# A change to a kernel

A Trainium2 kernel in Tile for eight cores. Each change is traced through the code before it is run; then its result is given, and at the end why.

## The inputs

From the reference program:

~~~python
kernel_name = 'mk_conv_preact_d2_conv_nhwc256_r2_291665'
_drawn_inputs = setup_float32
def setup_float32(seed: int=0):
    np.random.seed(seed)
    _w = jnp.asarray
    def _rec_inputs():
        import jax
        import jax.numpy as jnp
        _gk = jax.random.key(0)
        x = 7.22e-05 + 1 * jax.random.normal(jax.random.fold_in(_gk, 1), (32, 32, 32, 128), jnp.float32)
        return x
    x = _rec_inputs()
    def _L0_conv_setup():
        import jax, jax.numpy as jnp
        import numpy as np
        B, V, H, CIN, S = (32, 32, 32, 128, 128)
        key = jax.random.key(0)
        k1, k2 = jax.random.split(key)
        x = jax.random.normal(k1, (B, V, H, CIN), dtype=jnp.float32)
        accumulators = jax.random.uniform(k2, (V, H, CIN, S), dtype=jnp.float32, minval=0.1, maxval=1.1)
        return {'x': x, 'accumulators': accumulators}
    _L0_conv_all = _L0_conv_setup()
    _L0_conv_in = {k: v for k, v in _L0_conv_all.items() if k in ('accumulators',)}
    del _L0_conv_all
    def _L1_conv_setup():
        import jax, jax.numpy as jnp
        import numpy as np
        NEG_SLOPE = 0.01
        LN_EPS = 1e-05
        L2_EPS = 1e-12
        key = jax.random.key(0)
        ks = jax.random.split(key, 8)
        B, T, N, C = (16, 32, 32, 128)
        local_feat = jax.random.normal(ks[0], (B, T, N, C), dtype=jnp.float32)
        global_feat = jax.random.normal(ks[1], (B, C), dtype=jnp.float32)
        pos = jax.random.normal(ks[2], (B, T * N, 3), dtype=jnp.float32)
        adj_w = jax.random.normal(ks[3], (C, C), dtype=jnp.float32) * (1.0 / np.sqrt(C))
        affine_w = jax.random.normal(ks[4], (C, C), dtype=jnp.float32) * np.sqrt(2.0 / C)
        affine_b = jnp.zeros((C,), dtype=jnp.float32)
        ln_g = jnp.ones((C,), dtype=jnp.float32)
        ln_b = jnp.zeros((C,), dtype=jnp.float32)
        return {'local_feat': local_feat, 'global_feat': global_feat, 'pos': pos, 'adj_w': adj_w, 'affine_w': affine_w, 'affine_b': affine_b, 'ln_g': ln_g, 'ln_b': ln_b}
    _L1_conv_all = _L1_conv_setup()
    _L1_conv_in = {k: v for k, v in _L1_conv_all.items() if k in ('global_feat', 'pos', 'adj_w', 'affine_w', 'affine_b', 'ln_g', 'ln_b')}
    del _L1_conv_all
    return {'x': x, 'L0_conv_accumulators': _L0_conv_in['accumulators'], 'L1_conv_global_feat': _L1_conv_in['global_feat'], 'L1_conv_pos': _L1_conv_in['pos'], 'L1_conv_adj_w': _L1_conv_in['adj_w'], 'L1_conv_affine_w': _L1_conv_in['affine_w'], 'L1_conv_affine_b': _L1_conv_in['affine_b'], 'L1_conv_ln_g': _L1_conv_in['ln_g'], 'L1_conv_ln_b': _L1_conv_in['ln_b']}
def setup_float32(seed=0):
    import zlib
    import numpy as np
    out = dict(_drawn_inputs(seed))
    spreads = {'L1_conv_affine_b': (0.0, 0.1), 'L1_conv_ln_g': (1.0, 0.2), 'L1_conv_ln_b': (0.0, 0.1)}
    factors = {}
    for name, (base, spread) in spreads.items():
        noise = np.random.default_rng([zlib.crc32(name.encode()), seed]).standard_normal(out[name].shape)
        drawn = base * np.exp(spread * noise) if base else spread * noise
        out[name] = jnp.asarray(drawn.astype(out[name].dtype))
    for name, factor in factors.items():
        out[name] = (out[name] * factor).astype(out[name].dtype)
    return out
def setup_inputs():
    return {k: jnp.asarray(v).astype(jnp.bfloat16) for k, v in setup_float32(0).items()}
~~~

## The kernel

This version passes the check below.

~~~python
import numpy as np
from concourse import mybir
import concourse.bass as bass
from concourse.libnrt import PhysicalAddress
from concourse.replica_groups import get_dma_mask_from_physical, logical_to_physical_core_id
BF = mybir.dt.bfloat16
F = mybir.dt.float32
ALU = mybir.AluOpType
ACT = mybir.ActivationFunctionType
AX = mybir.AxisListType
ENG = mybir.EngineType
G8 = [list(range(8))]
LN2 = 0.6931471805599453
def input_shard_spec():
    a = ("core_a", "core_b", "hbm")
    return {
        "x": (None, a, None, None),
        "L0_conv_accumulators": (a, None, None, None),
    }
def kernel(tc, ins, outs):
    nc = tc.nc
    x_d = ins["x"][:, :, :, :]
    acc_d = ins["L0_conv_accumulators"][:, :, :, :]
    out_d = outs[0][:, :, :, :].rearrange("b h w c -> (b h w) c")
    pid = nc.sync.partition_id()
    nc.scalar.preload_act_table_set("natural_log_exp_and_others")
    from contextlib import ExitStack
    es = ExitStack()
    with es:
        const = es.enter_context(tc.sbuf_pool(name="const", bufs=1))
        main = es.enter_context(tc.sbuf_pool(name="main", bufs=1))
        work = es.enter_context(tc.sbuf_pool(name="work", bufs=2))
        epool = es.enter_context(tc.sbuf_pool(name="epool", bufs=4))
        xt = main.tile([128, 32, 128], BF, name="xt")
        xv = x_d.rearrange("b v h c -> (b v) h c")
        for k in range(4):
            nc.sync.dma_start(out=xt[:, 8 * k:8 * k + 8, :], in_=xv[:, 8 * k:8 * k + 8, :])
        accv = acc_d.rearrange("v (q two) (k j) s -> (two k) v q (j s)", two=2, j=2)
        acc = [main.tile([128, 4, 4, 256], BF, name="acc%d" % i) for i in range(4)]
        W = const.tile([128, 128], BF, name="W")
        Aw = const.tile([128, 128], BF, name="Aw")
        vecs = const.tile([128, 3, 128], BF, name="vecs")
        nc.scalar.dma_start(out=W[:], in_=ins["L1_conv_adj_w"][:, :])
        nc.scalar.dma_start(out=Aw[:], in_=ins["L1_conv_affine_w"][:, :])
        for i, n in enumerate(("L1_conv_affine_b", "L1_conv_ln_g", "L1_conv_ln_b")):
            nc.scalar.dma_start(out=vecs[:, i, :], in_=ins[n][:].partition_broadcast(128))
        for i in range(4):
            for v in range(4):
                nc.sync.dma_start(out=acc[i][:, v], in_=accv[:, v, 4 * i:4 * i + 4])
        ident = const.tile([128, 128], BF, name="ident")
        nc.gpsimd.memset(ident[:], 0.0)
        nc.gpsimd.affine_select(out=ident[:], in_=ident[:], compare_op=ALU.not_equal, fill=1.0, base=0,
                                pattern=[[-1, 128]], channel_multiplier=1)
        def block_ones(t, cols, step_p, step_c, width, val):
            nc.gpsimd.memset(t, val)
            nc.gpsimd.affine_select(out=t, in_=t, compare_op=ALU.is_ge, fill=0.0, base=0,
                                    pattern=[[-step_c, cols]], channel_multiplier=step_p)
            nc.gpsimd.affine_select(out=t, in_=t, compare_op=ALU.is_ge, fill=0.0, base=width - 1,
                                    pattern=[[step_c, cols]], channel_multiplier=-step_p)
        bsel = const.tile([128, 32], BF, name="bsel")
        block_ones(bsel[:], 32, 1, 4, 4, 2.0 ** -12)
        bselT = const.tile([32, 128], F, name="bselT")
        nc.gpsimd.memset(bselT[:], 1.0)
        nc.gpsimd.affine_select(out=bselT[:], in_=bselT[:], compare_op=ALU.is_ge, fill=0.0, base=0,
                                pattern=[[1, 128]], channel_multiplier=-4)
        nc.gpsimd.affine_select(out=bselT[:], in_=bselT[:], compare_op=ALU.is_ge, fill=0.0, base=3,
                                pattern=[[-1, 128]], channel_multiplier=4)
        gavg = const.tile([128, 32, 4], F, name="gavg")
        nc.gpsimd.memset(gavg[:], 0.25)
        nc.gpsimd.affine_select(out=gavg[:], in_=gavg[:], compare_op=ALU.is_ge, fill=0.0, base=0,
                                pattern=[[-4, 32], [0, 4]], channel_multiplier=1)
        nc.gpsimd.affine_select(out=gavg[:], in_=gavg[:], compare_op=ALU.is_ge, fill=0.0, base=3,
                                pattern=[[4, 32], [0, 4]], channel_multiplier=-1)
        ones = const.tile([128, 1], BF, name="ones")
        nc.gpsimd.memset(ones[:], 1.0)
        rnb = const.tile([128, 1], F, name="rnb")
        nc.gpsimd.memset(rnb[:], 20 * LN2)
        sb_ = const.tile([128, 1], F, name="sb_")
        nc.gpsimd.memset(sb_[:], -12 * LN2)
        esel = const.tile([128, 32, 64], BF, name="esel")
        nc.gpsimd.tensor_copy(esel[:], ident[:, 0:32].rearrange("p (h o) -> p h o", o=1).broadcast_to([128, 32, 64]))
        e_t = [main.tile([128, 4, 4, 33], BF, name="e%d" % i) for i in range(3)]
        for t in e_t:
            nc.gpsimd.memset(t[:, :, :, 32:33], 1.0)
        rhs2 = const.tile([128, 256], BF, name="rhs2")
        bcB = const.tile([128, 2, 128], BF, name="bcB")
        hs = [main.tile([128, 8, 129], BF, name="hs%d" % i) for i in range(2)]
        for t in hs:
            nc.gpsimd.memset(t[:, :, 128:129], 1.0)
        ps0 = tc.psum_pool(name="ps0", bufs=1)
        with ps0 as ps:
            awt = ps.tile([128, 128], BF, name="awt")
            nc.tensor.transpose(awt[:], Aw[:], ident[:])
            am = const.tile([128, 1], F, name="am")
            nc.vector.tensor_reduce(am[:], awt[:], axis=AX.X, op=ALU.add)
            nc.vector.tensor_scalar(am[:], am[:], 1.0 / 128, None, op0=ALU.mult)
            nc.vector.tensor_scalar(rhs2[:, 0:128], awt[:], am[:], None, op0=ALU.subtract)
            nc.vector.tensor_copy(rhs2[:, 128:256], W[:])
            bm = const.tile([128, 1], F, name="bm")
            nc.vector.tensor_reduce(bm[:], vecs[:, 0, :], axis=AX.X, op=ALU.add)
            nc.vector.tensor_scalar(bm[:], bm[:], 1.0 / 128, None, op0=ALU.mult)
            for i in range(2):
                nc.vector.tensor_scalar(bcB[:, i, :], vecs[:, 0, :], bm[:], None, op0=ALU.subtract)
            x2 = main.tile([128, 32, 128], BF, name="x2")
            s1 = ps.tile([32, 2, 128], F, name="s1")
            s2 = ps.tile([32, 2, 128], F, name="s2")
            xm = main.tile([128, 32, 32], BF, name="xm")
            xm1 = main.tile([128, 32, 32, 2], BF, name="xm1")
            for k in range(4):
                xk = xt[:, 8 * k:8 * k + 8, :]
                x2k = x2[:, 8 * k:8 * k + 8, :]
                nc.vector.tensor_tensor(x2k, xk, xk, op=ALU.mult)
                for h in range(8):
                    f = dict(start=(k == 0 and h == 0), stop=(k == 3 and h == 7), skip_group_check=True)
                    nc.tensor.matmul(s1[:, 0], lhsT=bsel[:], rhs=xt[:, 8 * k + h], **f)
                for h in range(8):
                    f = dict(start=(k == 0 and h == 0), stop=(k == 3 and h == 7), skip_group_check=True)
                    nc.tensor.matmul(s2[:, 0], lhsT=bsel[:], rhs=x2[:, 8 * k + h], **f)
            st = const.tile([32, 64], F, name="st")
            nc.vector.tensor_reduce(st[:, 0:32], s1[:, 0].rearrange("b (g i) -> b g i", i=4), axis=AX.X, op=ALU.add)
            nc.vector.tensor_reduce(st[:, 32:64], s2[:, 0].rearrange("b (g i) -> b g i", i=4), axis=AX.X, op=ALU.add)
            sg = const.tile([32, 8, 64], F, name="sg")
            with tc.collective(replica_groups=G8, shared_outs=[sg[:]], sems=1) as cc:
                inc = cc.remote_dma_broadcast_einops(sg[:], st[:], remote_sem=cc.sems[0], repeat="R p f -> S p R f")
                cc.wait_inc(cc.sems[0], inc, acquire=[sg[:]])
            for k in range(2):
                xk = xt[:, 16 * k:16 * k + 16, :].rearrange("p h (g i) -> p (h g) i", i=4)
                xmk = xm1[:, 16 * k:16 * k + 16].rearrange("p h g i -> p (h g) i")
                nc.vector.tensor_tensor(xmk, xk[:, :, 0:2], xk[:, :, 2:4], op=ALU.max)
                nc.vector.tensor_tensor(xm[:, 16 * k:16 * k + 16].rearrange("p h g -> p (h g)"), xmk[:, :, 0], xmk[:, :, 1], op=ALU.max)
            mv = const.tile([32, 64], F, name="mv")
            nc.vector.tensor_reduce(mv[:], sg.rearrange("b r f -> b f r"), axis=AX.X, op=ALU.add)
            ss = const.tile([32, 64], F, name="ss")
            tmp = const.tile([32, 32], F, name="tmp")
            nc.vector.tensor_tensor(tmp[:], mv[:, 0:32], mv[:, 0:32], op=ALU.mult)
            nc.vector.tensor_tensor(tmp[:], mv[:, 32:64], tmp[:], op=ALU.subtract)
            nc.vector.tensor_scalar(tmp[:], tmp[:], 0.0, 1e-5, op0=ALU.max, op1=ALU.add)
            nc.scalar.activation(tmp[:], tmp[:], ACT.Ln)
            nc.scalar.activation(ss[:, 0:32], tmp[:], ACT.Exp, scale=-0.5)
            nc.vector.scalar_tensor_tensor(ss[:, 32:64], mv[:, 0:32], -1.0, ss[:, 0:32], op0=ALU.mult, op1=ALU.mult)
            sse = ps.tile([128, 64], F, name="sse")
            nc.tensor.matmul(sse[:], lhsT=bselT[:], rhs=ss[:], start=True, stop=True)
            ssc = const.tile([128, 2, 32], BF, name="ssc")
            nc.vector.tensor_copy(ssc[:], sse.rearrange("p (t g) -> p t g", t=2))
            ssx = const.tile([128, 2, 128], BF, name="ssx")
            nc.vector.tensor_copy(ssx.rearrange("p t (g i) -> p (t g) i", i=4),
                                  ssc.rearrange("p t (g i) -> p (t g) i", i=1).broadcast_to([128, 64, 4]))
            nc.vector.tensor_tensor(xm[:], xm[:], ssc[:, 0:1, :].broadcast_to([128, 32, 32]), op=ALU.mult)
            nc.vector.tensor_tensor(xm[:], xm[:], ssc[:, 1:2, :].broadcast_to([128, 32, 32]), op=ALU.add)
            mx = const.tile([128, 128], BF, name="mx")
            nc.gpsimd.memset(mx[:, 32:128], 0.0)
            nc.vector.tensor_reduce(mx[:, 0:32], xm[:], axis=AX.X, op=ALU.max)
            mtp = ps.tile([128, 128], BF, name="mtp")
            nc.tensor.transpose(mtp[:], mx[:], ident[:])
            mT = const.tile([128, 128], BF, name="mT")
            mTn = const.tile([128, 2, 128], BF, name="mTn")
            nc.vector.tensor_copy(mT[:], mtp[:])
            for j in range(2):
                nc.vector.tensor_scalar(mTn[:, j, :], mtp[:], -1.0, None, op0=ALU.mult)
        xs = x2
        Y = main.tile([128, 4, 8, 128], BF, name="Y")
        x1 = [main.tile([128, 8, 128], BF, name="x1_%d" % i) for i in range(4)]
        bst = main.tile([128, 4, 4, 6], F, name="bst")
        def bn(b, ch):
            nc.vector.bn_stats(bst[:, b, ch, :], Y[:, ch].rearrange("p r (b f) -> p r b f", b=4)[:, :, b, :])
        with tc.collective(replica_groups=G8, shared_outs=[Y[:]], sems=4) as cc, \
                tc.psum_pool(name="psL0", bufs=2, reuse_waits="tile") as ps:
            def l0_exp(u):
                ch, u2 = divmod(u, 2)
                if u2 == 0:
                    sl = slice(8 * ch, 8 * ch + 8)
                    nc.vector.tensor_tensor(xs[:, sl, :], xt[:, sl, :], ssx[:, 0:1, :].broadcast_to([128, 8, 128]), op=ALU.mult)
                    nc.vector.tensor_tensor(xs[:, sl, :], xs[:, sl, :], ssx[:, 1:2, :].broadcast_to([128, 8, 128]), op=ALU.add)
                et = e_t[u % 3]
                yp = ps.tile([128, 2, 2, 128], F, name="yp")
                for q in range(2):
                    h0 = 4 * u + 2 * q
                    nc.tensor.matmul(yp[:, q], lhsT=esel[:, h0:h0 + 2, :].rearrange("p h k -> p (h k)"), rhs=mTn[:],
                                     start=(q == 0), stop=False, skip_group_check=True)
                    for j in range(2):
                        nc.tensor.matmul(yp[:, q, j], lhsT=xs[:, h0:h0 + 2, :].rearrange("p h (k j) -> p j (h k)", j=2)[:, j],
                                         rhs=ident[:], start=False, stop=True, skip_group_check=True)
                nc.scalar.activation(et.rearrange("p a v b -> p a b v")[:, :, 0:32, :],
                                     yp.rearrange("p q j (b v) -> p (q j) b v", v=4), ACT.Exp)
            def l0_out(u):
                ch, u2 = divmod(u, 2)
                et = e_t[u % 3]
                pt = ps.tile([128, 2, 512], F, name="pt")
                for q in range(2):
                    for v in range(4):
                        sl0 = (4 * q + v) * 33
                        for j in range(2):
                            for ab in range(2):
                                nc.tensor.matmul(pt[:, ab, sl0:sl0 + 33],
                                                 lhsT=acc[ch][64 * ab:64 * ab + 64, v, 2 * u2 + q, 128 * j:128 * j + 128],
                                                 rhs=et[64 * ab:64 * ab + 64, 2 * q + j, v, :],
                                                 start=(j == 0), stop=(j == 1), skip_group_check=True)
                R = ps.tile([128, 4, 128], F, name="R")
                for hh in range(4):
                    h = 4 * u + hh
                    nc.tensor.matmul(R[:, hh], lhsT=xt[:, h, :], rhs=ident[:], start=(hh == 0), stop=False, skip_group_check=True)
                    nc.tensor.matmul(R[:, hh], lhsT=esel[:, h, 0:1].broadcast_to([128, 128]), rhs=mT[:], start=False, stop=True, skip_group_check=True)
                L = work.tile([128, 4, 4, 33], F, name="L")
                nc.scalar.activation(L.rearrange("p (q a) v b -> p a q (v b)", a=2), pt[:, :, 0:264].rearrange("p a (q f) -> p a q f", q=2), ACT.Ln)
                T = work.tile([128, 4, 4, 32], F, name="T")
                nc.gpsimd.tensor_tensor(T.rearrange("p h v b -> p (h v) b"), L.rearrange("p h v b -> p (h v) b")[:, :, 0:32],
                                        L.rearrange("p h v b -> p (h v) b")[:, :, 32:33].broadcast_to([128, 16, 32]), op=ALU.subtract)
                xo = x1[ch].rearrange("p s (b v j) -> p j v (s b)", b=4, v=4)[:, 4 * u2:4 * u2 + 4]
                nc.vector.tensor_tensor(xo, T[:], R.rearrange("p h (b v) -> p h v b", v=4), op=ALU.add)
                if u2 == 1:
                    inc = cc.remote_dma_broadcast_einops(Y[:, ch], x1[ch][:], remote_sem=cc.sems[ch], rearrange="R P S F -> S P R F")
                    incs.append(inc)
            incs = []
            with tc.manual_schedule(engines={ENG.PE}):
                l0_exp(0)
                for u in range(8):
                    if u < 7:
                        l0_exp(u + 1)
                    l0_out(u)
            for ch in range(4):
                cc.wait_inc(cc.sems[ch], incs[ch], acquire=[Y[:, ch]])
            for b in range(4):
                for ch in range(4):
                    bn(b, ch)
        gat = [main.tile([128, 8, 512], BF, name="gat%d" % i) for i in range(8)]
        obs = [main.tile([128, 4, 128], BF, name="ob%d" % i) for i in range(8)]
        gm = const.tile([128, 4, 4], F, name="gm")
        m2 = const.tile([128, 4, 2], F, name="m2")
        bag = const.tile([128, 4, 2], F, name="bag")
        nmr = const.tile([128, 4], F, name="nmr")
        with tc.collective(replica_groups=G8, shared_outs=[t[:] for t in gat], sems=8) as cc, \
                tc.psum_pool(name="psS", bufs=3, reuse_waits="tile") as psS, \
                tc.psum_pool(name="psU", bufs=2, reuse_waits="tile") as psU, \
                tc.psum_pool(name="psM", bufs=1, reuse_waits="tile") as psM:
            def gn_finish(b0, b1):
                n = b1 - b0
                for b in range(b0, b1):
                    nc.vector.bn_aggr(bag[:, b], bst[:, b])
                nc.vector.tensor_copy(m2[:, b0:b1, 0], bag[:, b0:b1, 0])
                nc.vector.tensor_tensor(m2[:, b0:b1, 1], bag[:, b0:b1, 0], bag[:, b0:b1, 0], op=ALU.mult)
                nc.vector.tensor_tensor(m2[:, b0:b1, 1], m2[:, b0:b1, 1], bag[:, b0:b1, 1], op=ALU.add)
                gp = psM.tile([128, n, 2], F, name="gp", tag="misc")
                nc.tensor.matmul(gp.rearrange("p b t -> p (b t)"), lhsT=gavg.rearrange("p a b -> p (a b)"),
                                 rhs=m2[:, b0:b1, :].rearrange("p b t -> p (b t)"), start=True, stop=True)
                a = slice(b0, b1)
                nc.vector.tensor_copy(gm[:, a, 0:2], gp[:])
                nc.vector.tensor_tensor(gm[:, a, 2], gm[:, a, 0], gm[:, a, 0], op=ALU.mult)
                nc.vector.tensor_tensor(gm[:, a, 2], gm[:, a, 1], gm[:, a, 2], op=ALU.subtract)
                nc.vector.tensor_scalar(gm[:, a, 2], gm[:, a, 2], 0.0, 1e-5, op0=ALU.max, op1=ALU.add)
                nc.scalar.activation(gm[:, a, 3], gm[:, a, 2], ACT.Ln)
                nc.scalar.activation(gm[:, a, 3], gm[:, a, 3], ACT.Exp, scale=-0.5)
                nc.vector.scalar_tensor_tensor(nmr[:, a], gm[:, a, 0], -1.0, gm[:, a, 3], op0=ALU.mult, op1=ALU.mult)
            st_ = [dict() for _ in range(4)]
            def pro_g(b):
                g = work.tile([128, 4, 8, 32], BF, name="g")
                nc.vector.tensor_scalar(g[:], Y.rearrange("p a r (b f) -> p a r b f", b=4)[:, :, :, b, :],
                                        gm[:, b, 3:4], nmr[:, b:b + 1], op0=ALU.mult, op1=ALU.add)
                gf = g.rearrange("p a r f -> p (a r f)")
                g2 = work.tile([128, 1024], BF, name="g2")
                (nc.vector if b == 0 else nc.gpsimd).tensor_tensor(g2[:], gf, gf, op=ALU.mult)
                q = work.tile([128, 8, 128], BF, name="q")
                st_[b].update(gf=gf, g2=g2, q=q)
            def pro_x(b):
                xc = work.tile([128, 8, 128], BF, name="xc")
                for ch in range(4):
                    nc.gpsimd.tensor_copy(xc.rearrange("p j (r v ch) -> p ch r v j", ch=4, v=4)[:, ch],
                                          Y[:, ch].rearrange("p r (b v j) -> p r b v j", b=4, v=4)[:, :, b])
                st_[b].update(xc=xc)
            def pro_n(b):
                nq = psM.tile([128, 8], F, name="nq", tag="misc")
                g2 = st_[b]["g2"]
                for i in range(8):
                    nc.tensor.matmul(nq[:, i:i + 1], lhsT=g2[:, 128 * i:128 * i + 128], rhs=ones[:], start=True, stop=True, skip_group_check=True)
                rn = work.tile([128, 2, 8], F, name="rn")
                nc.vector.tensor_scalar(rn[:, 0], nq[:], 1e-24, None, op0=ALU.max)
                nc.scalar.activation(rn[:, 0], rn[:, 0], ACT.Ln, scale=2.0 ** 40)
                nc.scalar.activation(rn[:, 0], rn[:, 0], ACT.Exp, scale=-0.5, bias=rnb[:])
                nc.vector.tensor_scalar(rn[:, 1], rn[:, 0], 5.0, None, op0=ALU.mult)
                st_[b].update(rn=rn)
            def pro_hq(b, i2):
                hst, gf, q, rn = hs[b % 2], st_[b]["gf"], st_[b]["q"], st_[b]["rn"]
                hq = psM.tile([128, 2, 256], F, name="hq", tag="misc")
                for k in range(2):
                    i = 2 * i2 + k
                    nc.tensor.matmul(hq[:, k], lhsT=gf[:, 128 * i:128 * i + 128], rhs=rhs2[:], start=True, stop=True, skip_group_check=True)
                nc.vector.tensor_tensor(q[:, 2 * i2:2 * i2 + 2, :], hq[:, :, 128:256],
                                        rn[:, 0, 2 * i2:2 * i2 + 2].rearrange("p (i o) -> p i o", o=1).broadcast_to([128, 2, 128]), op=ALU.mult)
                nc.vector.tensor_tensor(hst[:, 2 * i2:2 * i2 + 2, 0:128], hq[:, :, 0:128], bcB[:], op=ALU.add)
            def pro_q(b):
                q = st_[b]["q"]
                qT = psM.tile([128, 8, 128], BF, name="qT", tag="misc")
                for i in range(8):
                    nc.tensor.transpose(qT[:, i], q[:, i], ident[:])
                qn = work.tile([128, 8, 128], BF, name="qn")
                nc.vector.tensor_copy(qn.rearrange("d j (rv ch) -> d ch rv j", ch=4),
                                      qT.rearrange("d (ch a) (r4 f) -> d ch (a r4 f)", ch=4, r4=4).rearrange("d ch (rv j) -> d ch rv j", j=8))
                st_[b].update(qf=qn.rearrange("d j p -> d (j p)"))
            us, Es = {}, {}
            def core_s(k):
                un, i = divmod(k, 8)
                b, hf = divmod(un, 2)
                S = psS.tile([128, 512], F, name="S")
                nc.tensor.matmul(S[:], lhsT=st_[b]["gf"][:, 128 * i:128 * i + 128], rhs=st_[b]["qf"][:, 512 * hf:512 * hf + 512], start=True, stop=True)
                E = epool.tile([128, 512], BF, name="E")
                nc.scalar.activation(E[:], S[:], ACT.Exp, scale=st_[b]["rn"][:, 1, i:i + 1])
                Es[k] = E
            def core_av(k):
                un, i = divmod(k, 8)
                if i == 0:
                    us[un] = psU.tile([128, 2, 512], F, name="u")
                u, E = us[un], Es.pop(k)
                for jj in range(4):
                    c0 = (jj % 2) * 129
                    nc.tensor.matmul(u[:, jj // 2, c0:c0 + 129], lhsT=E[:, 128 * jj:128 * jj + 128], rhs=hs[(un // 2) % 2][:, i, :],
                                     start=(i == 0 and jj % 2 == 0), stop=(i == 7), skip_group_check=True)
            ts_ = {}
            def post_a(un):
                u = us.pop(un)
                u4 = u[:, :, 0:258].rearrange("p a (c f) -> p a c f", c=2)
                sm = work.tile([128, 3, 4], F, name="sm")
                nc.scalar.activation(sm[:, 0].rearrange("p (a c) -> p a c", a=2), u4[:, :, :, 128], ACT.Square, scale=1e-5 ** 0.5)
                ust = work.tile([128, 4, 6], F, name="ust")
                uag = work.tile([128, 4, 2], F, name="uag")
                for jj in range(4):
                    nc.vector.bn_stats(ust[:, jj], u4[:, jj // 2, jj % 2, 0:128])
                for jj in range(4):
                    nc.vector.bn_aggr(uag[:, jj], ust[:, jj])
                nc.vector.tensor_tensor(sm[:, 1], uag[:, :, 1], sm[:, 0], op=ALU.add)
                nc.scalar.activation(sm[:, 2], sm[:, 1], ACT.Ln, scale=2.0 ** -24)
                nc.scalar.activation(sm[:, 2], sm[:, 2], ACT.Exp, scale=-0.5, bias=sb_[:])
                t = work.tile([128, 4, 128], BF, name="t")
                nc.vector.tensor_tensor(t.rearrange("p (a c) f -> p a c f", a=2), u4[:, :, :, 0:128],
                                        sm[:, 2].rearrange("p (a c o) -> p a c o", a=2, o=1).broadcast_to([128, 2, 2, 128]), op=ALU.mult)
                nc.gpsimd.tensor_tensor(t[:], t[:], vecs[:, 1:2, :].broadcast_to([128, 4, 128]), op=ALU.mult)
                nc.gpsimd.tensor_tensor(t[:], t[:], vecs[:, 2:3, :].broadcast_to([128, 4, 128]), op=ALU.add)
                t2 = work.tile([128, 4, 128], BF, name="t2")
                nc.vector.scalar_tensor_tensor(t2[:], t[:], 0.01, t[:], op0=ALU.mult, op1=ALU.max)
                ts_[un] = t2
            def post_b(un):
                b, hf = divmod(un, 2)
                t2 = ts_.pop(un)
                ym = psM.tile([128, 4, 128], BF, name="ym", tag="misc")
                for jj in range(4):
                    nc.tensor.transpose(ym[:, jj], st_[b]["xc"][:, 4 * hf + jj], ident[:])
                nc.vector.tensor_tensor(obs[un][:], t2[:], ym[:], op=ALU.add)
            def send(un):
                b, hf = divmod(un, 2)
                obf = obs[un].rearrange("p j c -> p (j c)")
                for arm in tc.SwitchCoreId([ENG.Pool], n=128):
                    r = arm.logical % 8
                    root = arm.logical - r
                    d = logical_to_physical_core_id(root, 0)
                    if r == 0:
                        if un == 0:
                            cc.wait_entry_barrier(synchronizes=[t_[:] for t_ in gat])
                        n_inc = sum(bin(get_dma_mask_from_physical(logical_to_physical_core_id(root + k, 0), d)).count("1") for k in range(1, 8))
                        cc.wait_inc(cc.sems[un], n_inc, acquire=[gat[un][:]])
                    else:
                        dst = PhysicalAddress.from_phys(d)
                        cc.remote_dma(gat[un][:, r, :], obf, remote_sem=cc.sems[un], pid=dst.pnc, routing_id=dst.rid,
                                      dma_engine_mask=get_dma_mask_from_physical(arm.pa.phys, d))
                ov = out_d.rearrange("(r b p f) c -> p r b (f c)", r=8, b=4, f=8)[:, :, b, 512 * hf:512 * hf + 512]
                nc.sync.dma_start(out=ov[:, 0], in_=obf, cond=(pid == 0))
                nc.sync.dma_start(out=ov[:, 1:8], in_=gat[un][:, 1:8], cond=(pid == 0))
            inj = {}
            def at(k, f, *a):
                inj.setdefault(k, []).append((f, a))
            for b in range(1, 4):
                o = 16 * (b - 1)
                at(o + 2, pro_g, b)
                at(o + 3, pro_x, b)
                at(o + 5, pro_n, b)
                for i2 in range(4):
                    at(o + 7 + i2, pro_hq, b, i2)
                at(o + 11, pro_q, b)
            for un in range(8):
                o = 8 * (un + 1)
                at(o, post_a, un)
                at(o + 4, post_b, un)
                at(o + 6, send, un)
            with tc.manual_schedule(engines={ENG.PE}):
                gn_finish(0, 1)
                pro_g(0)
                pro_n(0)
                for i2 in range(4):
                    pro_hq(0, i2)
                pro_q(0)
                pro_x(0)
                core_s(0)
                core_s(1)
                gn_finish(1, 4)
                for k in range(64):
                    if k + 2 < 64:
                        core_s(k + 2)
                    for f, a in inj.pop(k, ()):
                        f(*a)
                    core_av(k)
                for k in sorted(inj):
                    for f, a in inj[k]:
                        f(*a)
~~~

## The check

Each version is built for the chip and then run in the instruction-level simulator with its race detector on. The run must end, and the outputs must be finite and agree with the reference within bounds. A version can fail by a data race, a semaphore race, a deadlock, NaN or inf, wrong values, a read of memory that it has not written, or a refusal by the build. The simulator fills memory that was never written with NaN and refuses most reads of bytes that still belong to an earlier tile. Tile gives a tile its slot at its first write; tiles of one tag take their slots in the order in which the code first writes them, while other ready work may be reordered; a deadlock over slots is found when the kernel is built.

## Change 1, to the kernel above

~~~diff
--- before.py
+++ after.py
@@ -40,17 +40,14 @@
         W = const.tile([128, 128], BF, name="W")
         Aw = const.tile([128, 128], BF, name="Aw")
         vecs = const.tile([128, 3, 128], BF, name="vecs")
-        nc.scalar.dma_start(out=W[:], in_=ins["L1_conv_adj_w"][:, :])
-        nc.scalar.dma_start(out=Aw[:], in_=ins["L1_conv_affine_w"][:, :])
+        nc.sync.dma_start(out=W[:], in_=ins["L1_conv_adj_w"][:, :])
+        nc.sync.dma_start(out=Aw[:], in_=ins["L1_conv_affine_w"][:, :])
         for i, n in enumerate(("L1_conv_affine_b", "L1_conv_ln_g", "L1_conv_ln_b")):
-            nc.scalar.dma_start(out=vecs[:, i, :], in_=ins[n][:].partition_broadcast(128))
+            nc.sync.dma_start(out=vecs[:, i, :], in_=ins[n][:].partition_broadcast(128))
+        acc_loads = []
         for i in range(4):
             for v in range(4):
-                nc.sync.dma_start(out=acc[i][:, v], in_=accv[:, v, 4 * i:4 * i + 4])
-        ident = const.tile([128, 128], BF, name="ident")
-        nc.gpsimd.memset(ident[:], 0.0)
-        nc.gpsimd.affine_select(out=ident[:], in_=ident[:], compare_op=ALU.not_equal, fill=1.0, base=0,
-                                pattern=[[-1, 128]], channel_multiplier=1)
+                acc_loads.append(nc.sync.dma_start(out=acc[i][:, v], in_=accv[:, v, 4 * i:4 * i + 4]))
         def block_ones(t, cols, step_p, step_c, width, val):
             nc.gpsimd.memset(t, val)
             nc.gpsimd.affine_select(out=t, in_=t, compare_op=ALU.is_ge, fill=0.0, base=0,
@@ -59,6 +56,10 @@
                                     pattern=[[step_c, cols]], channel_multiplier=-step_p)
         bsel = const.tile([128, 32], BF, name="bsel")
         block_ones(bsel[:], 32, 1, 4, 4, 2.0 ** -12)
+        ident = const.tile([128, 128], BF, name="ident")
+        nc.gpsimd.memset(ident[:], 0.0)
+        nc.gpsimd.affine_select(out=ident[:], in_=ident[:], compare_op=ALU.not_equal, fill=1.0, base=0,
+                                pattern=[[-1, 128]], channel_multiplier=1)
         bselT = const.tile([32, 128], F, name="bselT")
         nc.gpsimd.memset(bselT[:], 1.0)
         nc.gpsimd.affine_select(out=bselT[:], in_=bselT[:], compare_op=ALU.is_ge, fill=0.0, base=0,
@@ -78,7 +79,9 @@
         sb_ = const.tile([128, 1], F, name="sb_")
         nc.gpsimd.memset(sb_[:], -12 * LN2)
         esel = const.tile([128, 32, 64], BF, name="esel")
-        nc.gpsimd.tensor_copy(esel[:], ident[:, 0:32].rearrange("p (h o) -> p h o", o=1).broadcast_to([128, 32, 64]))
+        nid = const.tile([128, 32], BF, name="nid")
+        nc.gpsimd.tensor_scalar(nid[:], ident[:, 0:32], -1.0, None, op0=ALU.mult)
+        nc.gpsimd.tensor_copy(esel[:], nid[:].rearrange("p (h o) -> p h o", o=1).broadcast_to([128, 32, 64]))
         e_t = [main.tile([128, 4, 4, 33], BF, name="e%d" % i) for i in range(3)]
         for t in e_t:
             nc.gpsimd.memset(t[:, :, :, 32:33], 1.0)
@@ -87,21 +90,28 @@
         hs = [main.tile([128, 8, 129], BF, name="hs%d" % i) for i in range(2)]
         for t in hs:
             nc.gpsimd.memset(t[:, :, 128:129], 1.0)
+        zt = const.tile([128, 512], BF, name="zt")
+        nc.vector.memset(zt[:], 0.0)
+        def warm(pool, n, **kw):
+            d = pool.tile([128, 512], F, name="warm", **kw)
+            for _ in range(n):
+                nc.tensor.matmul(d[:], lhsT=zt[:, 0:128], rhs=zt[:], start=True, stop=True, skip_group_check=True)
+        mxs = [const.tile([128, 128], BF, name="mx%d" % i) for i in range(2)]
+        mTs = [const.tile([128, 128], BF, name="mT%d" % i) for i in range(2)]
+        for t in mxs:
+            nc.gpsimd.memset(t[:], 0.0)
+        MR = [slice(0, 8), slice(8, 32)]
+        x2 = main.tile([128, 32, 128], BF, name="x2")
+        xs = x2
+        def xs_scale(ch):
+            sl = slice(8 * ch, 8 * ch + 8)
+            nc.vector.tensor_tensor(xs[:, sl, :], xt[:, sl, :], ssx[:, 0:1, :].broadcast_to([128, 8, 128]), op=ALU.mult)
+        def xs_shift(ch):
+            sl = slice(8 * ch, 8 * ch + 8)
+            nc.vector.tensor_tensor(xs[:, sl, :], xs[:, sl, :], ssx[:, 1:2, :].broadcast_to([128, 8, 128]), op=ALU.add)
         ps0 = tc.psum_pool(name="ps0", bufs=1)
-        with ps0 as ps:
-            awt = ps.tile([128, 128], BF, name="awt")
-            nc.tensor.transpose(awt[:], Aw[:], ident[:])
-            am = const.tile([128, 1], F, name="am")
-            nc.vector.tensor_reduce(am[:], awt[:], axis=AX.X, op=ALU.add)
-            nc.vector.tensor_scalar(am[:], am[:], 1.0 / 128, None, op0=ALU.mult)
-            nc.vector.tensor_scalar(rhs2[:, 0:128], awt[:], am[:], None, op0=ALU.subtract)
-            nc.vector.tensor_copy(rhs2[:, 128:256], W[:])
-            bm = const.tile([128, 1], F, name="bm")
-            nc.vector.tensor_reduce(bm[:], vecs[:, 0, :], axis=AX.X, op=ALU.add)
-            nc.vector.tensor_scalar(bm[:], bm[:], 1.0 / 128, None, op0=ALU.mult)
-            for i in range(2):
-                nc.vector.tensor_scalar(bcB[:, i, :], vecs[:, 0, :], bm[:], None, op0=ALU.subtract)
-            x2 = main.tile([128, 32, 128], BF, name="x2")
+        with ps0 as ps, tc.manual_schedule(engines={ENG.PE, ENG.DVE}):
+            warm(ps, 6)
             s1 = ps.tile([32, 2, 128], F, name="s1")
             s2 = ps.tile([32, 2, 128], F, name="s2")
             xm = main.tile([128, 32, 32], BF, name="xm")
@@ -119,6 +129,7 @@
             st = const.tile([32, 64], F, name="st")
             nc.vector.tensor_reduce(st[:, 0:32], s1[:, 0].rearrange("b (g i) -> b g i", i=4), axis=AX.X, op=ALU.add)
             nc.vector.tensor_reduce(st[:, 32:64], s2[:, 0].rearrange("b (g i) -> b g i", i=4), axis=AX.X, op=ALU.add)
+            warm(ps, 12)
             sg = const.tile([32, 8, 64], F, name="sg")
             with tc.collective(replica_groups=G8, shared_outs=[sg[:]], sems=1) as cc:
                 inc = cc.remote_dma_broadcast_einops(sg[:], st[:], remote_sem=cc.sems[0], repeat="R p f -> S p R f")
@@ -129,7 +140,9 @@
                 nc.vector.tensor_tensor(xmk, xk[:, :, 0:2], xk[:, :, 2:4], op=ALU.max)
                 nc.vector.tensor_tensor(xm[:, 16 * k:16 * k + 16].rearrange("p h g -> p (h g)"), xmk[:, :, 0], xmk[:, :, 1], op=ALU.max)
             mv = const.tile([32, 64], F, name="mv")
-            nc.vector.tensor_reduce(mv[:], sg.rearrange("b r f -> b f r"), axis=AX.X, op=ALU.add)
+            red = nc.vector.tensor_reduce(mv[:], sg.rearrange("b r f -> b f r"), axis=AX.X, op=ALU.add)
+            for d in acc_loads[4:]:
+                tc.add_manual_dep(d.ins, red.ins.name, mybir.DependencyInfo(mybir.DependencyClass.Sync, mybir.DependencyReason.DATA))
             ss = const.tile([32, 64], F, name="ss")
             tmp = const.tile([32, 32], F, name="tmp")
             nc.vector.tensor_tensor(tmp[:], mv[:, 0:32], mv[:, 0:32], op=ALU.mult)
@@ -145,19 +158,23 @@
             ssx = const.tile([128, 2, 128], BF, name="ssx")
             nc.vector.tensor_copy(ssx.rearrange("p t (g i) -> p (t g) i", i=4),
                                   ssc.rearrange("p t (g i) -> p (t g) i", i=1).broadcast_to([128, 64, 4]))
-            nc.vector.tensor_tensor(xm[:], xm[:], ssc[:, 0:1, :].broadcast_to([128, 32, 32]), op=ALU.mult)
-            nc.vector.tensor_tensor(xm[:], xm[:], ssc[:, 1:2, :].broadcast_to([128, 32, 32]), op=ALU.add)
-            mx = const.tile([128, 128], BF, name="mx")
-            nc.gpsimd.memset(mx[:, 32:128], 0.0)
-            nc.vector.tensor_reduce(mx[:, 0:32], xm[:], axis=AX.X, op=ALU.max)
-            mtp = ps.tile([128, 128], BF, name="mtp")
-            nc.tensor.transpose(mtp[:], mx[:], ident[:])
-            mT = const.tile([128, 128], BF, name="mT")
-            mTn = const.tile([128, 2, 128], BF, name="mTn")
-            nc.vector.tensor_copy(mT[:], mtp[:])
-            for j in range(2):
-                nc.vector.tensor_scalar(mTn[:, j, :], mtp[:], -1.0, None, op0=ALU.mult)
-        xs = x2
+            def m_part(i):
+                x_ = xm[:, MR[i], :]
+                n = MR[i].stop - MR[i].start
+                nc.vector.tensor_tensor(x_, x_, ssc[:, 0:1, :].broadcast_to([128, n, 32]), op=ALU.mult)
+                nc.vector.tensor_tensor(x_, x_, ssc[:, 1:2, :].broadcast_to([128, n, 32]), op=ALU.add)
+                nc.vector.tensor_reduce(mxs[i][:, MR[i]], x_, axis=AX.X, op=ALU.max)
+                mtp = ps.tile([128, 128], BF, name="mtp%d" % i)
+                nc.tensor.transpose(mtp[:], mxs[i][:], ident[:])
+                return mtp
+            mtp = m_part(0)
+            xs_scale(0)
+            nc.vector.tensor_copy(mTs[0][:], mtp[:])
+            xs_shift(0)
+            mtp = m_part(1)
+            xs_scale(1)
+            nc.vector.tensor_copy(mTs[1][:], mtp[:])
+            xs_shift(1)
         Y = main.tile([128, 4, 8, 128], BF, name="Y")
         x1 = [main.tile([128, 8, 128], BF, name="x1_%d" % i) for i in range(4)]
         bst = main.tile([128, 4, 4, 6], F, name="bst")
@@ -167,15 +184,14 @@
                 tc.psum_pool(name="psL0", bufs=2, reuse_waits="tile") as ps:
             def l0_exp(u):
                 ch, u2 = divmod(u, 2)
-                if u2 == 0:
-                    sl = slice(8 * ch, 8 * ch + 8)
-                    nc.vector.tensor_tensor(xs[:, sl, :], xt[:, sl, :], ssx[:, 0:1, :].broadcast_to([128, 8, 128]), op=ALU.mult)
-                    nc.vector.tensor_tensor(xs[:, sl, :], xs[:, sl, :], ssx[:, 1:2, :].broadcast_to([128, 8, 128]), op=ALU.add)
+                if u2 == 0 and ch > 1:
+                    xs_scale(ch)
+                    xs_shift(ch)
                 et = e_t[u % 3]
                 yp = ps.tile([128, 2, 2, 128], F, name="yp")
                 for q in range(2):
                     h0 = 4 * u + 2 * q
-                    nc.tensor.matmul(yp[:, q], lhsT=esel[:, h0:h0 + 2, :].rearrange("p h k -> p (h k)"), rhs=mTn[:],
+                    nc.tensor.matmul(yp[:, q], lhsT=esel[:, h0:h0 + 2, :].rearrange("p h k -> p (h k)"), rhs=mTs[min(ch, 1)].rearrange("p (o f) -> p o f", o=1).broadcast_to([128, 2, 128]),
                                      start=(q == 0), stop=False, skip_group_check=True)
                     for j in range(2):
                         nc.tensor.matmul(yp[:, q, j], lhsT=xs[:, h0:h0 + 2, :].rearrange("p h (k j) -> p j (h k)", j=2)[:, j],
@@ -199,7 +215,7 @@
                 for hh in range(4):
                     h = 4 * u + hh
                     nc.tensor.matmul(R[:, hh], lhsT=xt[:, h, :], rhs=ident[:], start=(hh == 0), stop=False, skip_group_check=True)
-                    nc.tensor.matmul(R[:, hh], lhsT=esel[:, h, 0:1].broadcast_to([128, 128]), rhs=mT[:], start=False, stop=True, skip_group_check=True)
+                    nc.tensor.matmul(R[:, hh], lhsT=ident[:, h:h + 1].broadcast_to([128, 128]), rhs=mTs[min(ch, 1)][:], start=False, stop=True, skip_group_check=True)
                 L = work.tile([128, 4, 4, 33], F, name="L")
                 nc.scalar.activation(L.rearrange("p (q a) v b -> p a q (v b)", a=2), pt[:, :, 0:264].rearrange("p a (q f) -> p a q f", q=2), ACT.Ln)
                 T = work.tile([128, 4, 4, 32], F, name="T")
@@ -211,17 +227,35 @@
                     inc = cc.remote_dma_broadcast_einops(Y[:, ch], x1[ch][:], remote_sem=cc.sems[ch], rearrange="R P S F -> S P R F")
                     incs.append(inc)
             incs = []
-            with tc.manual_schedule(engines={ENG.PE}):
+            def arrived(ch):
+                cc.wait_inc(cc.sems[ch], incs[ch], acquire=[Y[:, ch]])
+            with tc.manual_schedule(engines={ENG.PE, ENG.DVE}):
                 l0_exp(0)
+                awt = ps.tile([128, 2, 512], BF, name="awt", tag="pt")
+                nc.tensor.transpose(awt[:, 0, 0:128], Aw[:], ident[:])
+                am = const.tile([128, 1], F, name="am")
+                nc.vector.tensor_reduce(am[:], awt[:, 0, 0:128], axis=AX.X, op=ALU.add)
+                nc.vector.tensor_scalar(am[:], am[:], 1.0 / 128, None, op0=ALU.mult)
+                nc.vector.tensor_scalar(rhs2[:, 0:128], awt[:, 0, 0:128], am[:], None, op0=ALU.subtract)
+                nc.vector.tensor_copy(rhs2[:, 128:256], W[:])
+                bm = const.tile([128, 1], F, name="bm")
+                nc.vector.tensor_reduce(bm[:], vecs[:, 0, :], axis=AX.X, op=ALU.add)
+                nc.vector.tensor_scalar(bm[:], bm[:], 1.0 / 128, None, op0=ALU.mult)
+                for i in range(2):
+                    nc.vector.tensor_scalar(bcB[:, i, :], vecs[:, 0, :], bm[:], None, op0=ALU.subtract)
                 for u in range(8):
                     if u < 7:
                         l0_exp(u + 1)
                     l0_out(u)
-            for ch in range(4):
-                cc.wait_inc(cc.sems[ch], incs[ch], acquire=[Y[:, ch]])
-            for b in range(4):
-                for ch in range(4):
-                    bn(b, ch)
+                    if u in (4, 6):
+                        arrived(u // 2 - 2)
+                        for b in range(4):
+                            bn(b, u // 2 - 2)
+                arrived(2)
+                for b in range(4):
+                    bn(b, 2)
+                arrived(3)
+                bn(0, 3)
         gat = [main.tile([128, 8, 512], BF, name="gat%d" % i) for i in range(8)]
         obs = [main.tile([128, 4, 128], BF, name="ob%d" % i) for i in range(8)]
         gm = const.tile([128, 4, 4], F, name="gm")
@@ -261,9 +295,9 @@
                 q = work.tile([128, 8, 128], BF, name="q")
                 st_[b].update(gf=gf, g2=g2, q=q)
             def pro_x(b):
-                xc = work.tile([128, 8, 128], BF, name="xc")
+                xc = main.tile([128, 1024], BF, name="xc%d" % b)
                 for ch in range(4):
-                    nc.gpsimd.tensor_copy(xc.rearrange("p j (r v ch) -> p ch r v j", ch=4, v=4)[:, ch],
+                    nc.vector.tensor_copy(xc.rearrange("p (r v ch j) -> p ch r v j", ch=4, v=4, j=8)[:, ch],
                                           Y[:, ch].rearrange("p r (b v j) -> p r b v j", b=4, v=4)[:, :, b])
                 st_[b].update(xc=xc)
             def pro_n(b):
@@ -328,20 +362,23 @@
                 nc.vector.tensor_tensor(sm[:, 1], uag[:, :, 1], sm[:, 0], op=ALU.add)
                 nc.scalar.activation(sm[:, 2], sm[:, 1], ACT.Ln, scale=2.0 ** -24)
                 nc.scalar.activation(sm[:, 2], sm[:, 2], ACT.Exp, scale=-0.5, bias=sb_[:])
+                ts_[un] = (u4, sm)
+            def post_t(un):
+                u4, sm = ts_[un]
                 t = work.tile([128, 4, 128], BF, name="t")
                 nc.vector.tensor_tensor(t.rearrange("p (a c) f -> p a c f", a=2), u4[:, :, :, 0:128],
                                         sm[:, 2].rearrange("p (a c o) -> p a c o", a=2, o=1).broadcast_to([128, 2, 2, 128]), op=ALU.mult)
                 nc.gpsimd.tensor_tensor(t[:], t[:], vecs[:, 1:2, :].broadcast_to([128, 4, 128]), op=ALU.mult)
                 nc.gpsimd.tensor_tensor(t[:], t[:], vecs[:, 2:3, :].broadcast_to([128, 4, 128]), op=ALU.add)
+                ts_[un] = t
+            def post_b(un):
+                b, hf = divmod(un, 2)
+                t = ts_.pop(un)
                 t2 = work.tile([128, 4, 128], BF, name="t2")
                 nc.vector.scalar_tensor_tensor(t2[:], t[:], 0.01, t[:], op0=ALU.mult, op1=ALU.max)
-                ts_[un] = t2
-            def post_b(un):
-                b, hf = divmod(un, 2)
-                t2 = ts_.pop(un)
                 ym = psM.tile([128, 4, 128], BF, name="ym", tag="misc")
                 for jj in range(4):
-                    nc.tensor.transpose(ym[:, jj], st_[b]["xc"][:, 4 * hf + jj], ident[:])
+                    nc.tensor.transpose(ym[:, jj], st_[b]["xc"].rearrange("p (t j) -> p j t", j=8)[:, 4 * hf + jj], ident[:])
                 nc.vector.tensor_tensor(obs[un][:], t2[:], ym[:], op=ALU.add)
             def send(un):
                 b, hf = divmod(un, 2)
@@ -367,18 +404,21 @@
                 inj.setdefault(k, []).append((f, a))
             for b in range(1, 4):
                 o = 16 * (b - 1)
-                at(o + 2, pro_g, b)
+                at(o + 1, pro_g, b)
                 at(o + 3, pro_x, b)
-                at(o + 5, pro_n, b)
-                for i2 in range(4):
-                    at(o + 7 + i2, pro_hq, b, i2)
-                at(o + 11, pro_q, b)
+                at(o + 4, pro_n, b)
+                at(o + 5, pro_hq, b, 0)
+                at(o + 6, pro_hq, b, 1)
+                at(o + 7, pro_hq, b, 2)
+                at(o + 8, pro_hq, b, 3)
+                at(o + 10, pro_q, b)
             for un in range(8):
                 o = 8 * (un + 1)
                 at(o, post_a, un)
-                at(o + 4, post_b, un)
+                at(o + 2, post_t, un)
+                at(o + 5, post_b, un)
                 at(o + 6, send, un)
-            with tc.manual_schedule(engines={ENG.PE}):
+            with tc.manual_schedule(engines={ENG.PE, ENG.DVE}):
                 gn_finish(0, 1)
                 pro_g(0)
                 pro_n(0)
@@ -388,6 +428,8 @@
                 pro_x(0)
                 core_s(0)
                 core_s(1)
+                for b in range(1, 4):
+                    bn(b, 3)
                 gn_finish(1, 4)
                 for k in range(64):
                     if k + 2 < 64:
~~~

### Trace

1. The diff in order.
 - W, Aw and `vecs` loads move to the sync queue; the 16 `acc` loads are kept in `acc_loads`.
 - `ident` is built after `bsel`. `nid = -ident[:, 0:32]` is new, and `esel` is copied from `nid`.
 - `zt`, `warm`, `mxs`, `mTs`, `MR`, `xs_scale` and `xs_shift` are new; the `awt`/`bm` block leaves ps0.
 - ps0 gains manual order on PE and DVE, two warm calls, a manual dependency between `acc_loads[4:]` and `red`, and `m_part(0/1)`.
 - `l0_exp` reads `mTs[min(ch,1)]`; R reads `ident[:, h:h+1]` and `mTs`.
 - `awt` takes tag `pt`. `arrived` and `bn` move into the u loop; `bn(1..3, 3)` moves into the next collective.
 - `xc` becomes four `main` tiles written by VectorE; `post_t` splits off; injection times shift; manual order covers DVE.

2. Loads. `vecs`, W and Aw keep their names and their writers come before every reader in the code. A sync issue is an ordinary HWDGE load without cast. Nothing here loses a writer.

3. The manual dependency: could `tc.add_manual_dep(d.ins, red.ins.name, ...)` close a cycle? If loads 4 to 15 wait on `red`, then `red` needs `sg`, which needs `st`, which needs x, `bsel`, PE and VectorE. No acc tile is read before `l0_out`. If instead `red` waits on the loads, these need nothing from `red`. Either direction is acyclic. Sync is not manually scheduled, so later ready work can pass the held loads. The builder's acceptance of this call's arguments is not visible in the printed lines.

4. Sign and selection. `esel[p,h,:]` is now minus ident column h, and the yp matmul uses +mT, giving -m as `mTn` did. R must add +m: it now uses `ident[:, h:h+1].broadcast_to([128, 128])`, positive. Are there other `esel` readers left? Only yp. The signs agree.

5. Split maximum. `MR[0]` is rows 0 to 7, `MR[1]` rows 8 to 31. `mxs` are fully zeroed by GpSimd, then `tensor_reduce` fills columns 0:8 or 8:32; the transpose puts m for h on partition h. For u=0,1, ch=0 and h is 0..7: `mTs[0]`. For u=2, ch=1, h=8..11: `mTs[1]`. For u=7, ch=3, h=28..31: `mTs[1]`. Unselected rows are zero times finite values, so no NaN. The rhs `[128, 2, 128]` with step 0 matches `yp[:, q]` of `[128,2,128]`, 256 columns within one bank. `xm` is normalised once per row range, since 8 and 24 rows partition 32.

6. `xs` aliases `x2`. `xs_scale(0)` overwrites `x2[:, 0:8]` after the s2 matmuls read it; `sse` depends on s2 through `st`, so the overwrite is behind that chain. ch 0 and 1 are scaled in ps0, ch 2 and 3 by `u2 == 0 and ch > 1` at u=4 and u=6. Each chunk is handled once.

7. PSUM space. ps0: warm, s1, s2, sse, mtp0, mtp1, six banks. The second warm tile takes the first's slot after its six matmuls, which lie earlier on PE; nobody reads warm, and `zt` is memset. psL0: yp 1, pt 2, R 1 bank, times two buffers, eight. `awt` in BF is 2048 bytes per partition inside a pt slot. All its readers precede `l0_out(0)` in DVE order, so its release comes before pt of u=1 needs that slot. Transposing into 128 contiguous BF columns is legal.

8. SBUF space, in bytes per partition with 32-byte padding. Main: xt 8192, acc 32768, e 3168, hs 4160, xm 2048, xm1 4096, x2 8192, Y 8192, x1 8192, bst 384, gat 65536, obs 8192, xc 8192: 161312. Const: 13760, with zt 1024, nid 64, mxs 512, mTs 512, esel 4096 and sg 2048 in it. Work: L 2112, T, g, g2, q and qn 2048 each, rn 64, sm 64, ust 96, uag 32, t and t2 1024 each: 14656, doubled 29312. epool 4096. Total 208480. The Trainium skill (SBUF) puts usable space near 208 KiB, 212992 bytes, so about 4.5 KB remain.

9. Arrivals. `incs` gets ch at u=1,3,5,7. `arrived(0)` stands after `l0_out(4)`, `arrived(1)` after `l0_out(6)`; 2 and 3 follow the loop. Could VectorE waiting on chunk 0 stall a peer's chunk 0? Every core issues it at u=1, whose producers precede the wait on PE and DVE. By the same order chunk 1 (u=3) precedes its wait. `xs_scale(3)` in `l0_exp(6)` comes after `bn(b,0)`, which only delays it. No cross-core cycle.

10. `bn`. Chunks 0, 1 and 2 get all four b; chunk 3 gets b=0, then 1..3 before `gn_finish(1, 4)`. `gn_finish(0, 1)` reads only `bst[:, 0]`, complete by then. `Y[:, 3]` was acquired by `arrived(3)` earlier, which also covers the late reads.

11. Does in-order DVE meet a slot held by a later reader? Every misc tile (gp, nq, hq, qT, ym) is finished inside its own function. u: `post_t(un)` at 8un+10 reads `u4`; u of un+2 is first written at 8un+16. sm(un) is last read at 8un+10, and its slot is next needed at 8un+24. t(un) is written at 8un+10 and read at 8un+13; the next t at 8un+18 has the other buffer.

12. Batch tiles. `pro_g(b)` runs at 16b-15; g of b-2 is last read by `core_s(16b-17)`, called at step 16b-19. rn at 16b-12 clears the same point. qn at 16b-6 precedes its first use, `core_s(16b)` at step 16b-2. `hs[b % 2]` is written at 16b-11 to 16b-8, while `core_av` of b-2 ends at 16b-17. For b=3 these are 33, 36, 42 and 37..40, against 29, 46 and 31. The earlier schedule is still safe.

13. `xc`. The old tile put element (j, r v ch) at j·128+t; the new puts t·8+j with the same t=(r v ch), and `post_b` views it as `"p (t j) -> p j t"`, picking j=4hf+jj. The strided transpose input is an SBUF operand; the output stays contiguous. `pro_x(b)` at 16b-13 precedes `post_b(2b)` at 16b+13; `pro_x(0)` precedes the loop.

14. Tail. For un=7, keys 64, 66, 69 and 70 run sorted: post_a, post_t, post_b, send. `ts_` holds (u4, sm), then t, then is popped. Each `obs` is written before its send, and the send's increments are untouched.

15. Forecast. No definite fault appears. The riskiest new access is the early VectorE read of Y inside the manually ordered loop; `cc.wait_inc(cc.sems[ch], incs[ch], acquire=[Y[:, ch]])` before each `bn` closes it. The residual risk is the builder's treatment of the manual dependency and the thin SBUF margin. The version is expected to pass.

Verdict before the run: it passes the check (chance of passing: 80 in 100).

### Result

The version passed the check.

## Why change 1 passed

A near version deadlocked:

~~~text
concourse.bass_interp.DeadlockException: Deadlock detected!
Tile xc_1366 (needed by I-1367, InstTensorCopy from kernel.py::300) is waiting for a slot of tag 'xc' (without tag= or offset=, a tile's tag is its name) of pool 'work' (bufs=2); all of that tag's slots are held by xc_923, xc_988.
Tile hq_1401 (needed by I-1402, InstMatmult from kernel.py::319) is waiting for a slot of tag 'misc' of pool 'psM' (bufs=1); all of that tag's slots are held by nq_1379.
If the tiles on a line above must be live at the same time, raise bufs= for their tag or give some of them another tag.
[cut]
~~~

From that version to this one:

~~~diff
--- before.py
+++ after.py
@@ -102,5 +102,6 @@
             nc.gpsimd.memset(t[:], 0.0)
         MR = [slice(0, 8), slice(8, 32)]
-        xs = main.tile([128, 32, 128], BF, name="xs")
+        x2 = main.tile([128, 32, 128], BF, name="x2")
+        xs = x2
         def xs_scale(ch):
             sl = slice(8 * ch, 8 * ch + 8)
@@ -112,5 +113,4 @@
         with ps0 as ps, tc.manual_schedule(engines={ENG.PE, ENG.DVE}):
             warm(ps, 6)
-            x2 = main.tile([128, 32, 128], BF, name="x2")
             s1 = ps.tile([32, 2, 128], F, name="s1")
             s2 = ps.tile([32, 2, 128], F, name="s2")
@@ -296,5 +296,5 @@
                 st_[b].update(gf=gf, g2=g2, q=q)
             def pro_x(b):
-                xc = work.tile([128, 1024], BF, name="xc")
+                xc = main.tile([128, 1024], BF, name="xc%d" % b)
                 for ch in range(4):
                     nc.vector.tensor_copy(xc.rearrange("p (r v ch j) -> p ch r v j", ch=4, v=4, j=8)[:, ch],
~~~

The easiest break is `xc`, because change 1 moves its copies to VectorE and manually orders that engine. The line that holds is `xc = main.tile([128, 1024], BF, name="xc%d" % b)`: four names, each its own slot, so `pro_x` never waits for a release. The other lines of that diff, which make `xs` an alias of `x2`, only pay for it: by the counting of step 8, four `xc` tiles beside a separate `xs` of 8192 bytes would come to 216672, over 212992. The message names neither tile.

The near version kept two `work` slots. `pro_x(2)` runs at key 19, but batch 0's tile is last read by `post_b(1)` at key 21. VectorE stops at `pro_x(2)`, so the read of `nq` in `pro_n(2)` (key 20) never runs. `misc` has one slot, so `pro_hq(2, 0)` waits. It also has key 21 but was registered earlier, so on TensorE it precedes `post_b(1)`'s transposes, the only release of the old `xc`. The message names both links: `xc_1366` blocked by `xc_923` and `xc_988`, `hq_1401` by `nq_1379`. Tiles of one tag are first written in code order, and `pro_x(2)` is the first that finds both slots taken, so the three `xc` tiles are those of batches 0, 1 and 2. Their numbers fit: 923 and 988 lie close together, as `pro_x(0)` just before the loop and `pro_x(1)` at key 3 do, and 1366 comes sixteen keys later.

The deciding rule, from the check's text and the code: a slot is granted at first write, and a manually ordered engine cannot pass a blocked write. The kernel before the change also had two slots, but copied with `nc.gpsimd.tensor_copy`, and GpSimd was outside `manual_schedule(engines={ENG.PE})`; nothing earlier in TensorE's order needed `pro_x(2)`.

On a chip. No chip run of this version is shown, and a pass in the simulator leaves that open.

The trace in hindsight. The forecast was right. 

The deciding question was not asked. Step 1 notes four `main` tiles and step 13 checks their layout and first read, but neither compares `pro_x(2)` at key 19 with `post_b(1)` at key 21. Step 11 tests this slot question for misc, `u`, `sm` and `t`, and step 12 compares reuse with last read for `g`, `rn` and `hs`; neither takes up `xc`, and step 15 ranks the Y read as riskiest.

The SBUF total of 208480 recounts correctly, as do the keys in steps 11 to 14. Step 3 rested on a builder call whose handling is not printed. The pass settles that the call builds, that memory fits and that the early chunk waits do not deadlock.

To carry over. When writes to a rotating tile move onto a manually ordered engine, compare the key of each reuse with the key of the old tile's last reader, and follow what that reader's engine must finish first, single-slot tags included.
